# A change to a kernel

A Trainium2 kernel in raw Bass. Each change is traced through the code before it is run; then its result is given, and at the end why.

## The inputs

From the reference program:

~~~python
kernel_name = 'mk_early_fusion_embed_d1_tok_img1024_r4_af8871'
~~~

The reference program's inputs, by name, type and shape:

~~~text
x: float32 [32, 96, 96, 3]
x_txt: int32 [32, 32]
L0_tok_W_proj: float32 [256, 768]
L0_tok_b_proj: float32 [256]
L0_tok_pos_emb: float32 [36, 256]
L0_txt_weights: float32 [1026, 256]
L0_attn_W_x: float32 [512, 256]
L0_attn_b_x: float32 [512]
L0_attn_W_g: float32 [512, 256]
L0_attn_b_g: float32 [512]
L0_attn_conv_w: float32 [512, 1, 3]
L0_attn_conv_b: float32 [512]
L0_attn_A_raw: float32 [512, 16]
L0_attn_B_ssm: float32 [512, 16]
L0_attn_C_ssm: float32 [512, 16]
L0_attn_W_dt: float32 [512, 256]
L0_attn_b_dt: float32 [512]
L0_attn_W_out: float32 [256, 512]
L0_attn_b_out: float32 [256]
L0_attn_ln_g: float32 [256]
L0_attn_ln_b: float32 [256]
L0_ffn_router_w: float32 [4, 256]
L0_ffn_rn_g: float32 [256]
L0_ffn_rn_b: float32 [256]
L0_ffn_w1: float32 [4, 256, 512]
L0_ffn_ln_g: float32 [4, 512]
L0_ffn_ln_b: float32 [4, 512]
L0_ffn_w2: float32 [4, 512, 256]
L0_ffn_on_g: float32 [256]
L0_ffn_on_b: float32 [256]
~~~

## The kernel

This version passes the check below. Parts that the changes do not touch are left out, as marked.

~~~python
from contextlib import ExitStack
import concourse.bass as bass
from concourse import mybir
F32 = mybir.dt.float32
F32R = mybir.dt.float32r
I32 = mybir.dt.int32
ALU = mybir.AluOpType
ACT = mybir.ActivationFunctionType
AX = mybir.AxisListType.X
P = 128
def build_kernel(nc, ins, out):
    B, IMG, _, CH = ins["x"].shape
    LT = ins["x_txt"].shape[1]
    D, PD = ins["L0_tok_W_proj"].shape
    PS = 16
    HP = IMG // PS
    LI = HP * HP
    L = LI + LT
    H, S = ins["L0_attn_A_raw"].shape
    E, _, HF = ins["L0_ffn_w1"].shape
    N = L * B
    NT = N // P
    TPT = P // B
    NTI = LI // TPT
    DC, HC = D // P, H // P
    EPS = 1e-5
    BLOCKS = [(n, min(512, N - n)) for n in range(0, N, 512)]
    NB = len(BLOCKS)
    GB = B // 2
    ROWS = GB * HP
    CK = PD // P
    KT = CK // 2
    PWC = PS * CH
    NH0 = NT - NTI
    QN, QH = 16, H // HC // 16
    QC = QH * HC
    stack = ExitStack()
    with stack:
        def sb(name, shape, dt=F32):
            return stack.enter_context(nc.sbuf_tensor(name, shape, dt))
        sems = {}
        def sem(name):
            if name not in sems:
                sems[name] = stack.enter_context(nc.semaphore(name))
            return sems[name]
        ident = sb("ident", [P, P])
        vec = sb("vec", [P, 52])
        cw = sb("cw", [P, HC, 3])
        rowid = sb("rowid", [P, 1])
        mv0 = sb("mv0", [P, NT, 2])
        sd0 = sb("sd0", [P, NT])
        rs0 = sb("rs0", [P, NT])
        nmr0 = sb("nmr0", [P, NT])
        bst = sb("bst", [P, 6])
        bst1 = sb("bst1", [P, 2, 6])
        bst2 = sb("bst2", [P, 2, 6])
        bst3 = sb("bst3", [P, 2, 6])
        mv1 = sb("mv1", [P, NT, 2])
# ... lines 59 to 99 left out
        def at(name, shape, offset, dt=F32):
            return nc.alloc_sbuf_tensor_at(name, shape, dt, offset=offset)
        def size(*shape):
            n = 4
            for s in shape:
                n *= s
            return (n + 63) // 64 * 64
        def place(start, end, *wanted):
            got = []
            for name, shape, *dt in wanted:
                got.append(at(name, shape, start, *dt))
                start += size(*shape[1:])
            assert start <= end, (wanted[-1][0], start, end)
            return got
# ... lines 114 to 120 left out
        TOP = nc.sbuf_usable_end
        xT_hi, xT_lo = place(R1, R2, ("xT_hi", [P, DC, N], F32R), ("xT_lo", [P, DC, N], F32R))
        y = at("y", [P, H // HC, L], R1)
        WT = place(R2, R3, *[(f"WT{w}_{v}", [P, DC, H], F32R) for w in ("dt", "x", "g") for v in ("hi", "lo")])
        WT = [WT[0:2], WT[2:4], WT[4:6]]
# ... lines 126 to 131 left out
        ur, hb, gb0 = place(R3, R4, ("ur", [P, 2, N + 2 * B]), ("hb", [P, 2, N]), ("gb0", [P, N]))
# ... lines 133 to 152 left out
        gb = [gb0, gb1]
# ... lines 154 to 166 left out
        h0d = nc.dram_tensor("h0_spill", [NT, P, D], F32).ap()
        kpd = nc.dram_tensor("ssm_kernels", [QN, 2 * L - 1, QC], F32).ap()
        bank = [stack.enter_context(nc.psum_tensor(f"bank{i}", [P, 512], F32)) for i in range(8)]
# ... lines 170 to 172 left out
        def rows(name):
            a = ins[name]
            while len(a.shape) > 1:
                a = a.rearrange("a b -> (a b)")
            return a.rearrange("(r p) -> r p", p=P)
        def vecs(name):
            first = 0
            for n in VECS:
                count = rows(n).shape[0]
                if n == name:
                    return first, count
                first += count
        VECS = ["L0_attn_b_x", "L0_attn_b_g", "L0_attn_b_dt", "L0_attn_conv_b", "L0_ffn_rn_g", "L0_ffn_rn_b"]
        NV = sum(rows(n).shape[0] for n in VECS)
        bx0, bg0, bdt0, cb0, rng0, rnb0 = (vecs(n)[0] for n in VECS)
        state = lambda n: ins[n].rearrange("(c p) s -> p c s", p=P)
        TILE_ORDER = list(range(NTI, NT)) + list(range(NTI))
        BLOCK_ORDER = [3, 4, 0, 1, 2]
        H0_OUT = [(0, NH0), (NH0, NH0 + 3), (NH0 + 3, NH0 + 6), (NH0 + 6, NT)]
        def ready_tiles(nb):
            t0, t1 = BLOCKS[nb][0] // P, (BLOCKS[nb][0] + BLOCKS[nb][1]) // P
            return 1 + max(TILE_ORDER.index(t) for t in range(t0, t1))
        PREP = [("pos", 0), ("pos", 1), ("vec",)] + [("wp", c) for c in range(0, CK, 2)]
        IMAGES = [("img", half, g, wp) for g in range(2) for wp in range(HP) for half in range(2)]
        WEIGHTS = [("w", w, dc) for w in range(3) for dc in range(DC)]
        A_RING = PREP + IMAGES + WEIGHTS
        LAST_IMAGES = (len(PREP) + len(IMAGES) - 2, len(PREP) + len(IMAGES) - 1)
        def a_reader(q):
            kind = A_RING[q][0]
            if kind == "img":
                return "act" if q % 2 else "dve"
            return "act" if kind == "wp" else "dve"
        def a_read(q):
            who = a_reader(q)
            return who, sum(a_reader(k) == who for k in range(q + 1))
        A_STEPS = [("ring", q) for q in range(len(PREP))]
# ... lines 209 to 217 left out
        FB = [list(range(i, min(i + 2, NT))) for i in range(0, NT, 2)]
        PAIR0 = {1: 0, 2: 3, 3: 5}
        EXPERTS = [("hid", 0, 0), ("hid", 0, 1), ("hid", 1, 0), ("hid", 1, 1), ("w2", 0), ("hid", 2, 0), ("hid", 2, 1),
                   ("w2", 1), ("hid", 3, 0), ("hid", 3, 1), ("w2", 2), ("w2", 3)]
        BESIDE = [["x2"], [], ["x2T0", "x2T1"], ["z00"], ["z10"], ["z01"], ["z11"], ["std", "+yT0"],
# ... lines 223 to 236 left out
        PROLOGUE = {(-2, 7): [("gram", 0)], (-2, 8): [("gram", 1)], (-2, 9): [("gram", 2)], (-2, 10): [("gram", 3)],
                    (-1, 2): [("w2split", 0)], (0, 3): [("w2split", 1)]}
        F_STEPS = []
# ... lines 240 to 244 left out
                if b >= 1 and n in (1, 2):
                    F_STEPS.append((f"fin{(1, 2).index(n) + 1}", b - 1))
                if b >= 0 and n == 2:
                    F_STEPS.append(("route3", b))
        F_STEPS += [("fin1", len(FB) - 1), ("fin2", len(FB) - 1)]
        AUX = [s for s in F_STEPS if s[0] in ("yT", "out", "x2T", "z0", "z1", "stdT", "gram")]
        C_STEPS = [("proj", 0), ("proj", 1), ("turn", 0), ("proj", 2), ("turn", 1), ("proj", 3), ("kernels",), ("turn", 2),
                   ("turn", 3)]
        KERNEL_SUMS = {("turn", 0): [0], ("turn", 1): [1, 2], (3, 1): [3]}
        MIX_LAG = 3
        def reached(nb, lag):
            n0, w = BLOCKS[nb]
            return max(0, n0 - lag * B), (N if nb == NB - 1 else n0 + w - lag * B)
        C_RING = []
        for step in C_STEPS:
            if step[0] == "kernels":
                C_RING.append(("kT",))
            if step[0] == "turn":
                C_RING += [("uT", step[1], k) for k in range(B // 4)]
        def c_reader(q):
            if C_RING[q][0] != "uT":
                return "dve"
            _, j, k = C_RING[q]
            return "act" if (k < 3, True, k % 2 == 0, k % 2 == 0)[j] else "dve"
        def c_read(q):
            who = c_reader(q)
            return who, sum(c_reader(k) == who for k in range(q + 1))
        G_RING = [("rw",), ("cbc",), ("wo", 0), ("wo", 1)] + [("w1T", e, k) for e in range(E) for k in range(2)]
        BEHIND = {15: [0], 19: [1], 29: [2, 3]}
        GRAM = [(0, 0, 1.0), (1, 0, 2.0), (1, P, 1.0)]
        AUX = G_RING + AUX
        AUX_READ = {"yT": "aux_read_dve", "stdT": "aux_read_act", "out": "aux_read_dve", "x2T": "logits",
                    "z0": "aux_read_dve", "z1": "aux_read_dve", "gram": "aux_read_dve", "rw": "aux_read_dve",
                    "cbc": "aux_read_dve", "wo": "aux_read_dve"}
        def reader(job):
            if job[0] == "w1T":
                return ("aux_read_act", "aux_read_dve")[job[2]]
            return AUX_READ[job[0]]
        def aux_read(q):
            name = reader(AUX[q])
            return name, sum(reader(j) == name for j in AUX[:q + 1])
        def hid_job(b, e, k):
            return (b * E + e) * 2 + k
        def store(eng, i):
            if i < 0:
                return
            eng.wait_ge(sem("result"), i + 1)
            src = acc[:, i // 2 % 2, i % 2, :]
            eng.dma_start(out[:, TPT * i:TPT * (i + 1), :].rearrange("b t d -> t b d"), src).then_inc(
                sem(f"out_stored{i % 4}"), 16)
        def h0_out(eng):
            for n in range(len(H0_OUT)):
                eng.wait_ge(sem(f"h0_stored{n}"), 32 if n == len(H0_OUT) - 1 else 16)
        def split3(pe, out_ap, a_hi, a_lo, b_hi, b_lo, start, stop):
            pe.matmul(out_ap, a_hi, b_hi, start=start, stop=False)
            pe.matmul(out_ap, a_hi, b_lo, start=False, stop=False)
            return pe.matmul(out_ap, a_lo, b_hi, start=False, stop=stop)
        def copy_b(act, o, i, bias):
            return act.activation(o, i, ACT.Identity, bias=bias)
        def log1p(act, q):
            w = BLOCKS[BLOCK_ORDER[q // HC]][1]
            act.wait_ge(sem("dt_exp"), q + 1)
            act.activation(spt[:, q % 4, 0:w], spt[:, q % 4, 0:w], ACT.Ln, bias=onec[:]).then_inc(sem("dt_ln"), 1)
        def patches(ps, half, g, wp):
            dst = patchT[:].rearrange("p c (hp wp) b -> p c hp wp b", wp=HP)[
                :, half * KT:(half + 1) * KT, :, wp, g * GB:(g + 1) * GB]
            return dst, ps[:, 0:KT * ROWS].rearrange("p (k b hp) -> p k hp b", k=KT, hp=HP)
        def mix(dve, c):
            j, (a, b) = c // NB, reached(c % NB, 2)
            dve.wait_ge(sem("gated"), c + 1)
            h = hb[:, j % 2, a:b]
            dve.tensor_tensor(h, h, ur[:, j % 2, B + a:B + b], ALU.add).then_inc(sem("mixed"), 1)
        def turned(eng, j, who, behind=()):
            for k in range(B // 4):
                q = C_RING.index(("uT", j, k))
                if c_reader(q) != who:
                    continue
                eng.wait_ge(sem("c_ps"), q + 1)
                dst = U2[:, j, :, 4 * k:4 * k + 4]
                src = bank[4 + q % 4][0:L, :].rearrange("p (b h) -> p h b", b=4)
                ins_ = (eng.activation(dst, src, ACT.Identity) if who == "act" else eng.tensor_copy(dst, src))
                ins_.then_inc(sem(f"c_read_{who}"), 1)
                for c in behind[:1]:
                    mix(eng, c)
                behind = behind[1:]
            for c in behind:
                mix(eng, c)
        Z_ORDER = [s for s in F_STEPS if s[0] in ("z0", "z1")]
        def z_count(kind, i):
            return Z_ORDER.index((kind, i)) + 1
        def var_count(kind, i):
            return 2 * z_count(kind, i)
        def spread(a, w):
            return a.rearrange("p (t o) -> p t o", o=1).broadcast_to([P, w, E])
        block = stack.enter_context(nc.Block())
        @block.sync
        def _(sp):
# ... lines 342 to 354 left out
            for n, (m0, m1) in enumerate(H0_OUT):
# ... lines 356 to 366 left out
                if n == 0:
                    for k in range(2):
                        sp.dma_start(bcs[:, k], state(("L0_attn_B_ssm", "L0_attn_C_ssm")[k])).then_inc(sem("bcs_in"), 16)
                    sp.dma_start(cw[:], ins["L0_attn_conv_w"].rearrange("(c p) o k -> p c (o k)", p=P)).then_inc(
                        sem("cw_in"), 16)
                    for t, name in ((bout_b, "L0_attn_b_out"), (lng_b, "L0_attn_ln_g"), (lnb_b, "L0_attn_ln_b"),
# ... lines 373 to 380 left out
            sp.wait_ge(sem("zrow_stored"), 64)
            sp.dma_start(kpd[:, 0:L, :].rearrange("q k c -> k q c"),
                         kt[:].rearrange("k q j h -> k q (j h)")).then_inc(sem("kernels_stored"), 16)
            sp.wait_ge(sem("kernels_stored"), 16)
            sp.dma_start(rwt[:], ins["L0_ffn_router_w"]).then_inc(sem("router_in"), 16)
            for q in range(QN):
                if q == 0:
                    sp.wait_ge(sem("kernel_sum"), HC)
                if q == 2:
                    sp.wait_ge(sem("gated"), HC * NB)
                if q >= 3:
                    sp.wait_ge(sem("ssm_mm"), 2 * (q - 2))
                src = bass.AP(kpd.tensor, kpd.offset + q * (2 * L - 1) * QC, [[QC, L], [1, L * QC]])
                sp.dma_start(Tb[q % 3][:].rearrange("s t c -> s (t c)"), src).then_inc(sem(f"toep_in{q % 3}"), 16)
                if q == 2:
                    sp.wait_ge(sem("g_mm"), HC * NB)
                if 2 <= q < 2 + E:
                    sp.dma_start(w1c[:, q - 2], ins["L0_ffn_w1"][q - 2].rearrange("(c p) h -> p c h", p=P)).then_inc(
                        sem("w1_in"), 16)
                if q == 2 + E:
                    sp.dma_start(gfb[:], ins["L0_ffn_ln_g"].partition_broadcast(P)).then_inc(sem("gfb_in"), 16)
                    sp.wait_ge(sem("c_ps"), len(C_RING))
                    for n in range(3):
                        sp.dma_start(lb12[n * E:(n + 1) * E, :], ins["L0_ffn_ln_b"]).then_inc(sem("lb_in"), 16)
# ... lines 405 to 423 left out
        def _(pool):
# ... lines 425 to 428 left out
            pool.iota(rowid[:], pattern=[[0, 1]], base=0, channel_multiplier=1,
                      allow_small_or_imprecise_dtypes=True).then_inc(sem("consts"), 1)
            pool.iota(tf[:, 7, :], pattern=[[1, LT]], base=0, channel_multiplier=0,
                      allow_small_or_imprecise_dtypes=True).then_inc(sem("consts"), 1)
            pool.memset(zrow[:], 0.0).then_inc(sem("zrow"), 1)
            pool.memset(epsc[:], EPS).then_inc(sem("consts"), 1)
            pool.memset(onec[:], 1.0).then_inc(sem("consts"), 1)
            pool.iota(kio[:], pattern=[[-1, L]], base=L - 1, channel_multiplier=0,
                      allow_small_or_imprecise_dtypes=True).then_inc(sem("consts"), 1)
            pool.iota(eid[:], pattern=[[1, E]], base=0, channel_multiplier=0,
                      allow_small_or_imprecise_dtypes=True).then_inc(sem("consts"), 1)
            pool.memset(m12[:], 0.0).then_inc(sem("m12"), 1)
            for n in range(3):
# ... lines 442 to 450 left out
                               pattern=[[0, 1]], channel_multiplier=-1).then_inc(sem("mAB"), 1)
            pool.wait_ge(sem("adt"), 1)
            pool.wait_ge(sem("consts"), 6)
            h0_out(pool)
            pool.wait_ge(sem("zrow_stored"), 64)
            for j in range(HC):
                pool.tensor_tensor(Eb[:, j], adt[:, j].rearrange("p (o s) -> p o s", o=1).broadcast_to([P, L, S]),
                                   kio[:].rearrange("p (k o) -> p k o", o=1).broadcast_to([P, L, S]),
                                   ALU.mult).then_inc(sem("exponent"), 1)
            for c in range(HC * NB):
                j, (a, b) = c // NB, reached(c % NB, 2)
                pool.wait_ge(sem("conv"), c + 1)
                mid = ur[:, j % 2, B + a:B + b]
                pool.tensor_tensor(mid, mid, hb[:, j % 2, a:b], ALU.subtract).then_inc(sem("u_minus_h"), 1)
                pool.wait_ge(sem("u_minus_h"), c + 1)
                pool.wait_ge(sem("gate"), c + 1)
                pool.tensor_tensor(mid, mid, gb[j % 2][:, a:b], ALU.mult).then_inc(sem("gated"), 1)
            pool.wait_ge(sem("w1g_mult"), DC)
            pool.memset(Bst[:].bitcast(F32), 0.0).then_inc(sem("std_zero"), 1)
            pool.wait_ge(sem("g_ps"), 4)
            pool.memset(stdT[:].bitcast(F32), 0.0).then_inc(sem("std_zero"), 1)
            linked = [0]
            def link(ins_):
                linked[0] += 1
                ins_.then_inc(sem("pool_link"), 1)
                pool.wait_ge(sem("pool_link"), linked[0])
            def row_inputs(i):
                pool.wait_ge(sem(f"h0_back{i % 2}"), 16 * (i // 2 + 1))
                pool.wait_ge(sem("nmr0"), 1)
                if i >= 2:
                    pool.wait_ge(sem("r1"), i - 1)
                pool.tensor_scalar(xb[:, i % 2, :], h0r[:, i % 2, :], rs0[:, i:i + 1], nmr0[:, i:i + 1],
                                   ALU.mult, ALU.add).then_inc(sem("xb0"), 1)
                pool.wait_ge(sem("xb0"), i + 1)
                pool.wait_ge(sem("rows_in"), 80)
                pool.tensor_tensor(xb[:, i % 2, :], xb[:, i % 2, :], bout_b[:], ALU.add).then_inc(sem("xb"), 1)
                pool.tensor_tensor(h0r[:, i % 2, :], h0r[:, i % 2, :], lnb_b[:], ALU.add).then_inc(sem("h0b"), 1)
            row_inputs(0)
            for kind, *rest in F_STEPS:
# ... lines 490 to 492 left out
                elif kind == "x2T":
                    pool.wait_ge(sem("x2"), i + 1)
                    pool.tensor_tensor(h1[:, i, :], h1[:, i, :], onb_b[:], ALU.add).then_inc(sem("h1b"), 1)
                elif kind == "route2":
                    t0, t1 = FB[i][0], FB[i][-1] + 1
# ... lines 498 to 500 left out
                    for d in range(1, E):
                        o = PAIR0[d]
                        pool.tensor_tensor(pr[:, :, o:o + E - d], g[:, :, d:E], g[:, :, 0:E - d], ALU.subtract).then_inc(
                            sem("pair"), 1)
                    pool.wait_ge(sem("pair"), 3 * (i + 1))
# ... lines 506 to 524 left out
                elif kind == "fin2":
                    for n, t in enumerate(FB[i]):
# ... lines 527 to 529 left out
                        pool.wait_ge(sem("h1b"), t + 1)
                        pool.tensor_tensor(a, a, h1[:, t, :], ALU.add).then_inc(sem("result"), 1)
        @block.tensor
        def _(pe):
            def project_dt(q):
                nb, j = BLOCK_ORDER[q // HC], q % HC
                n0, w = BLOCKS[nb]
                pe.wait_ge(sem("xT"), ready_tiles(nb))
                if q >= 4:
                    pe.wait_ge(sem("dt_read"), q - 3)
# ... lines 540 to 549 left out
            for step in A_STEPS:
                if step[0] == "ring":
                    q = step[1]
                    kind, *rest = A_RING[q]
                    if q >= 4:
                        who, n = a_read(q - 4)
                        pe.wait_ge(sem(f"a_read_{who}"), n)
                    ps = bank[q % 4]
                    if kind == "vec":
# ... lines 559 to 585 left out
                elif step[0] == "a1":
# ... lines 587 to 595 left out
                    else:
                        pe.wait_ge(sem("posb"), 2)
                        for q in LAST_IMAGES:
                            who, n = a_read(q)
                            pe.wait_ge(sem(f"a_read_{who}"), n)
                        for c in range(CK):
                            pe.matmul(ps, patchT[:, c, TPT * i:TPT * (i + 1), :].rearrange("p t b -> p (t b)"),
# ... lines 603 to 616 left out
                    project_dt(step[1])
            for q in range(2, HC * NB):
                project_dt(q)
            ring = 0
            for step in C_STEPS:
                if step[0] == "proj":
                    j = step[1]
                    for nb, (n0, w) in enumerate(BLOCKS):
                        c = j * NB + nb
                        for wt, first, done, read in ((1, 0, "u_mm", "ur"), (2, 2, "g_mm", "gate")):
                            if c >= 2:
                                pe.wait_ge(sem(read), c - 1)
                            for dc in range(DC):
                                mm = split3(pe, bank[first + c % 2][:, 0:w], WT[wt][0][:, dc, j * P:(j + 1) * P],
                                            WT[wt][1][:, dc, j * P:(j + 1) * P], xT_hi[:, dc, n0:n0 + w],
                                            xT_lo[:, dc, n0:n0 + w], dc == 0, dc == DC - 1)
                            mm.then_inc(sem(done), 1)
                    continue
                count = 1 if step[0] == "kernels" else B // 4
                for k in range(count):
                    if ring >= 4:
                        who, n = c_read(ring - 4)
                        pe.wait_ge(sem(f"c_read_{who}"), n)
                    ps = bank[4 + ring % 4]
                    if step[0] == "kernels":
# ... lines 642 to 644 left out
                    else:
                        j = step[1]
                        if j == 0:
                            pe.wait_ge(sem("dt_read"), HC * NB)
                        pe.wait_ge(sem("mixed"), NB * (j + 1))
                        for b in range(4 * k, 4 * k + 4):
                            mm = pe.transpose(ps[0:L, (b % 4) * P:(b % 4 + 1) * P],
                                              hb[:, j % 2, :].rearrange("p (t b) -> p t b", b=B)[:, :, b], ident[:])
                    mm.then_inc(sem("c_ps"), 1)
                    ring += 1
            pe.wait_ge(sem("ur"), HC * NB)
            pe.wait_ge(sem("gate"), HC * NB)
            for q in (len(C_RING) - 2, len(C_RING) - 1):
                who, n = c_read(q)
                pe.wait_ge(sem(f"c_read_{who}"), n)
            aux = 0
            def aux_bank():
                nonlocal aux
                if aux >= 4:
                    name, n = aux_read(aux - 4)
                    pe.wait_ge(sem(name), n)
                aux += 1
                return bank[4 + (aux - 1) % 4]
# ... lines 668 to 695 left out
            for v in range(2 * QN):
                q = v // 2
                pe.wait_ge(sem(f"toep_in{q % 3}"), 16 * (q // 3 + 1))
                if v >= 4:
                    pe.wait_ge(sem("y_dve" if v % 2 else "y_act"), (v - 4) // 2 + 1)
                for k in range(4):
                    hq = 4 * v + k
# ... lines 703 to 810 left out
        def _(act):
# ... lines 812 to 815 left out
            def copy(o, i):
                return act.activation(o, i, ACT.Identity)
# ... lines 818 to 821 left out
            act.wait_ge(sem("consts"), 6)
            act.activation(atmp[:], atmp[:], ACT.Ln, bias=onec[:]).then_inc(sem("a_ln"), 1)
            for step in A_STEPS:
                if step[0] == "ring":
# ... lines 826 to 850 left out
                elif kind == "a3":
                    act.wait_ge(sem("mv0"), m + 1)
                    act.activation(sd0[:, i:i + 1], mv0[:, i, 1:2], ACT.Sqrt, bias=epsc[:]).then_inc(sem("sd0"), 1)
                elif kind == "a4":
                    act.wait_ge(sem("xT_ps"), m + 1)
# ... lines 856 to 865 left out
            for step in C_STEPS:
                if step[0] == "proj":
                    j = step[1]
                    if j == 0:
                        act.wait_ge(sem("ur_pads"), 2)
                    for nb, (n0, w) in enumerate(BLOCKS):
                        c = j * NB + nb
                        act.wait_ge(sem("u_mm"), c + 1)
                        if j >= 2:
                            act.wait_ge(sem("mixed"), NB * (j - 1))
                        copy_b(act, ur[:, j % 2, B + n0:B + n0 + w], bank[c % 2][:, 0:w], vec[:, bx0 + j:bx0 + j + 1]
                               ).then_inc(sem("ur"), 1)
                        act.wait_ge(sem("g_mm"), c + 1)
                        if j >= 2:
                            act.wait_ge(sem("gated"), NB * (j - 1))
                        if j == 1:
                            act.wait_ge(sem("zrow_stored"), 64)
                            h0_out(act)
                        act.activation(gb[j % 2][:, n0:n0 + w], bank[2 + c % 2][:, 0:w], ACT.Sigmoid,
                                       bias=vec[:, bg0 + j:bg0 + j + 1]).then_inc(sem("gate"), 1)
                        a, b = reached(nb, 1)
                        act.wait_ge(sem("ur"), c + 1)
                        act.wait_ge(sem("cw_in"), 16)
                        if j >= 2:
                            act.wait_ge(sem("c_ps"), 1 + max(q for q, r in enumerate(C_RING) if r[0:2] == ("uT", j - 2)))
                        act.activation(hb[:, j % 2, a:b], ur[:, j % 2, B + a:B + b], ACT.Identity, scale=cw[:, j, 1:2],
                                       bias=vec[:, cb0 + j:cb0 + j + 1]).then_inc(sem("h_init"), 1)
                elif step[0] == "turn":
                    turned(act, step[1], "act")
                if step == ("turn", 0):
                    act.wait_ge(sem("adt"), 1)
                    act.activation(wmix[:], adt[:], ACT.Exp).then_inc(sem("a_d"), 1)
                    for j in range(HC):
                        act.wait_ge(sem("exponent"), j + 1)
                        act.activation(Eb[:, j], Eb[:, j], ACT.Exp).then_inc(sem("powers"), 1)
            for v in range(0, 2 * QN, 2):
# ... lines 902 to 919 left out
            for kind, *rest in F_STEPS:
# ... lines 921 to 930 left out
                elif kind == "gram":
                    n = AUX.index((kind, i))
                    act.wait_ge(sem("gram_mm"), i + 1)
                    for dc, c0, times in GRAM:
                        act.activation(G_hi[:, dc, i * D + c0:i * D + c0 + P],
                                       bank[4 + n % 4][:, dc * D + c0:dc * D + c0 + P], ACT.Identity,
                                       scale=times).then_inc(sem("G_hi"), 1)
                elif kind == "w2split":
                    act.wait_ge(sem("w2_in"), 16)
                    es = slice(2 * i, 2 * i + 2)
                    copy(w2_hi[:, es], w2raw[:, es]).then_inc(sem("w2_hi"), 1)
                elif kind == "ln1":
                    ts = slice(FB[i][0], FB[i][-1] + 1)
                    act.wait_ge(sem("mv1"), ts.stop)
                    act.activation(sd1[:, ts], mv1[:, ts, 1], ACT.Sqrt, bias=epsc[:]).then_inc(sem("sd1"), 1)
                elif kind == "x2":
                    ts = slice(FB[i][0], FB[i][-1] + 1)
                    act.wait_ge(sem("mv2"), ts.stop)
                    act.activation(sd2[:, ts], mv2[:, ts, 1], ACT.Sqrt, bias=epsc[:]).then_inc(sem("sd2"), 1)
                elif kind == "x2T":
                    if i % 2 == 0:
                        ts = slice(i, FB[i // 2][-1] + 1)
                        act.wait_ge(sem("v2n"), i // 2 + 1)
                        act.activation(rs2r[:, ts], v2n[:, ts], ACT.Sqrt, bias=epsc[:]).then_inc(sem("sdr"), 1)
                    act.wait_ge(sem("x2T_ps"), i + 1)
                    if i == 0:
# ... lines 957 to 960 left out
                elif kind == "std":
                    ts = slice(FB[i][0], FB[i][-1] + 1)
                    act.wait_ge(sem("var_ok"), ts.stop)
                    act.activation(stdE[:, ts, :], varE[:, ts, :], ACT.Sqrt, bias=epsc[:], scale=1.0 / HF).then_inc(
                        sem("stdE"), 1)
                elif kind == "stdT":
# ... lines 967 to 987 left out
                elif kind == "fin2":
                    ts = slice(FB[i][0], FB[i][-1] + 1)
                    act.wait_ge(sem("mv3"), ts.stop)
                    act.activation(sd3[:, ts], mv3[:, ts, 1], ACT.Sqrt, bias=epsc[:]).then_inc(sem("sd3"), 1)
        @block.vector
        def _(dve):
            linked = [0]
            def link(ins_):
                linked[0] += 1
                ins_.then_inc(sem("dve_link"), 1)
                dve.wait_ge(sem("dve_link"), linked[0])
            def mark(ins_):
                linked[0] += 1
                ins_.then_inc(sem("dve_link"), 1)
                return linked[0]
            def need(n):
                dve.wait_ge(sem("dve_link"), n)
            def signal(ins_, name, n):
                ins_.then_inc(sem(name), 1)
                dve.wait_ge(sem(name), n)
# ... lines 1008 to 1023 left out
            dve.wait_ge(sem("araw_in"), 16)
            dve.tensor_scalar(atmp[:], araw[:], 40.0, None, ALU.min).then_inc(sem("a_capped"), 1)
            dve.tensor_copy(sel[:], ident[0:LI, 0:LI].rearrange("p (t o) -> p t o", o=1).broadcast_to([LI, LI, B])
                            ).then_inc(sem("posb"), 1)
            dve.wait_ge(sem("pos_in"), 32)
            dve.tensor_tensor(posb[:], posb[:], bpb[:], ALU.add).then_inc(sem("posb"), 1)
            for step in A_STEPS:
                if step[0] == "ring":
# ... lines 1032 to 1037 left out
                    if kind == "vec":
                        dve.tensor_copy(vec[:, 0:NV], ps[:, 0:NV]).then_inc(sem("a_read_dve"), 1)
                    elif kind == "pos":
                        k = rest[0]
# ... lines 1042 to 1068 left out
                elif kind == "a4":
                    dve.wait_ge(sem("xT_hi"), m + 1)
                    dve.tensor_tensor(xT_lo[:, :, i * P:(i + 1) * P],
                                      bank[6 + m % 2][:, 0:D].rearrange("p (c n) -> p c n", c=DC),
                                      xT_hi[:, :, i * P:(i + 1) * P].bitcast(F32), ALU.subtract).then_inc(sem("xT"), 1)
            dve.wait_ge(sem("xT_ps"), NT)
            for q in range(HC * NB + 2):
                if q < HC * NB:
                    w, j = BLOCKS[BLOCK_ORDER[q // HC]][1], q % HC
                    dve.wait_ge(sem("dt_mm"), q + 1)
                    dve.tensor_scalar(spt[:, q % 4, 0:w], bank[4 + q % 4][:, 0:w], vec[:, bdt0 + j:bdt0 + j + 1], 40.0,
                                      ALU.add, ALU.min).then_inc(sem("dt_capped"), 1)
                if q >= 2:
                    k = q - 2
# ... lines 1083 to 1091 left out
            link(dve.tensor_scalar(amat[:], amat[:], -1.0, None, ALU.mult))
            dve.wait_ge(sem("dt_read"), HC * NB)
            link(dve.reduce_sum(dt1[:], dts[:], AX))
            link(dve.tensor_scalar(dtc[:], dt1[:], 1.0 / N, 0.001, ALU.mult, ALU.max))
            link(dve.tensor_scalar(dt1[:], dtc[:], 2.0, None, ALU.min))
            dve.tensor_tensor(adt[:], amat[:], dt1[:].rearrange("p (c o) -> p c o", o=1).broadcast_to([P, HC, S]),
                              ALU.mult).then_inc(sem("adt"), 1)
            dve.wait_ge(sem("x"), NT)
            dve.scalar_tensor_tensor(nmr0[:], mv0[:, :, 0], -1.0, rs0[:], ALU.mult, ALU.mult).then_inc(sem("nmr0"), 1)
            dve.wait_ge(sem("a_ps"), len(A_RING))
            for k in range(2):
                dve.memset(ur[:, k].rearrange("p (a c) -> p a c", c=B)[:, ::N // B + 1, :], 0.0).then_inc(
                    sem("ur_pads"), 1)
            def kernel_sum(j):
                if j == 0:
                    link(dve.tensor_scalar(winv[:], amat[:], 1e-6, None, ALU.add))
                    link(dve.reciprocal(winv[:], winv[:]))
                    dve.wait_ge(sem("a_d"), 1)
                    link(dve.scalar_tensor_tensor(wmix[:], wmix[:], 1.0, winv[:], ALU.subtract, ALU.mult))
                    dve.wait_ge(sem("bcs_in"), 32)
                    link(dve.tensor_tensor(wmix[:], wmix[:], bcs[:, 0], ALU.mult))
                    link(dve.tensor_tensor(wmix[:], wmix[:], bcs[:, 1], ALU.mult))
                dve.wait_ge(sem("powers"), j + 1)
                signal(dve.tensor_tensor(Eb[:, j], Eb[:, j],
                                         wmix[:, j].rearrange("p (o s) -> p o s", o=1).broadcast_to([P, L, S]),
                                         ALU.mult), "power_w", j + 1)
                dve.reduce_sum(Kk[:, j, :], Eb[:, j], AX).then_inc(sem("kernel_sum"), 1)
            for step in C_STEPS:
                if step[0] == "proj":
                    j = step[1]
                    for nb in range(NB):
                        c, (a, b) = j * NB + nb, reached(nb, 1)
                        dve.wait_ge(sem("h_init"), c + 1)
                        if nb == NB - 1:
                            dve.wait_ge(sem("ur_pads"), 2)
                        u, h = ur[:, j % 2], hb[:, j % 2, a:b]
                        link(dve.scalar_tensor_tensor(h, u[:, a:b], cw[:, j, 0:1], h, ALU.mult, ALU.add))
                        dve.scalar_tensor_tensor(h, u[:, 2 * B + a:2 * B + b], cw[:, j, 2:3], h, ALU.mult, ALU.add
                                                 ).then_inc(sem("conv"), 1)
                        for k in KERNEL_SUMS.get((j, nb), []):
                            kernel_sum(k)
                        if c >= MIX_LAG:
                            mix(dve, c - MIX_LAG)
                elif step[0] == "turn":
                    last = range(HC * NB - MIX_LAG, HC * NB) if step[1] == HC - 2 else ()
                    turned(dve, step[1], "dve", last)
                    for k in KERNEL_SUMS.get(step, []):
                        kernel_sum(k)
                else:
                    q = C_RING.index(("kT",))
                    dve.wait_ge(sem("c_ps"), q + 1)
                    dve.tensor_copy(kt[:].rearrange("k q j h -> k j q h"),
                                    bank[4 + q % 4][0:L, :].rearrange("k (j q h) -> k j q h", j=HC, h=QH)).then_inc(
                                        sem("kt_ready"), 1)
                    dve.wait_ge(sem("kt_ready"), 1)
                    dve.sem_inc(sem("c_read_dve"), 1)
            for v in range(1, 2 * QN, 2):
# ... lines 1149 to 1155 left out
                if v in (11, 13, 15, 17):
                    e = (v - 11) // 2
                    for dc in range(DC):
                        k = e * DC + dc
                        dve.tensor_scalar(w1c[:, e, dc, :], w1c[:, e, dc, :], w1m[:, k:k + 1], None, ALU.add).then_inc(
                            sem("w1_centred"), 1)
                if v == 17:
# ... lines 1163 to 1166 left out
                    for dc in range(DC):
                        dve.tensor_copy(zjunk[:, 0, dc * P:(dc + 1) * P],
                                        vec[:, rnb0 + dc:rnb0 + dc + 1].broadcast_to([P, P])).then_inc(
                                            sem("rnb_spread"), 1)
                        link(dve.tensor_scalar(rg[:, dc, :], rwT[:, dc, :], vec[:, rng0 + dc:rng0 + dc + 1], None,
                                               ALU.mult))
                    signal(dve.tensor_copy(rg_hl[:, :, 0, :], rg[:]), "router_split", 1)
                    dve.tensor_tensor(rg_hl[:, :, 1, :], rg[:], rg_hl[:, :, 0, :].bitcast(F32), ALU.subtract).then_inc(
                        sem("router_split"), 1)
                if v in (19, 21):
# ... lines 1177 to 1185 left out
                if v in (25, 27):
                    dc = (v - 25) // 2
                    dve.wait_ge(sem("w1g_hi"), dc + 1)
                    dve.tensor_tensor(w1g_lo[:, :, dc, :], w1p[:, :, dc, :], w1g_hi[:, :, dc, :].bitcast(F32),
                                      ALU.subtract).then_inc(sem("w1g_split"), 1)
                if v == 29:
                    dve.wait_ge(sem("lb_in"), 48)
# ... lines 1193 to 1199 left out
                    for k in range(E):
                        dve.tensor_scalar(Bst[0:3 * E, k, :], lb12[:], m12[:, k:k + 1], None, ALU.mult).then_inc(
                            sem("Bst"), 1)
            for k in range(2):
                js = slice(2 * k, 2 * k + 2)
                dve.wait_ge(sem("Wo_hi"), k + 1)
                dve.tensor_tensor(Wo_lo[:, js, :].rearrange("p j d -> p (j d)"), bank[4 + G_RING.index(("wo", k)) % 4][:],
                                  Wo_hi[:, js, :].rearrange("p j d -> p (j d)").bitcast(F32), ALU.subtract).then_inc(
                                      sem("aux_read_dve"), 1)
            for q in range(4, len(G_RING)):
# ... lines 1210 to 1214 left out
            for kind, *rest in F_STEPS:
                i = rest[0]
                if kind == "gram":
                    ps = bank[4 + AUX.index((kind, i)) % 4]
                    dve.wait_ge(sem("G_hi"), len(GRAM) * (i + 1))
                    for dc, c0, times in GRAM:
                        cols = slice(i * D + c0, i * D + c0 + P)
                        dve.scalar_tensor_tensor(G_lo[:, dc, cols], ps[:, dc * D + c0:dc * D + c0 + P], times,
                                                 G_hi[:, dc, cols].bitcast(F32), ALU.mult, ALU.subtract).then_inc(
                                                     sem("G_lo"), 1)
                    dve.wait_ge(sem("G_lo"), len(GRAM) * (i + 1))
# ... lines 1226 to 1236 left out
                elif kind == "w2split":
                    dve.wait_ge(sem("w2_hi"), i + 1)
                    es = slice(2 * i, 2 * i + 2)
                    dve.tensor_tensor(w2_lo[:, es], w2raw[:, es], w2_hi[:, es].bitcast(F32), ALU.subtract).then_inc(
                        sem("w2_split"), 1)
                elif kind == "out":
# ... lines 1243 to 1247 left out
                elif kind == "ln1":
# ... lines 1249 to 1262 left out
                    for n, t in enumerate(tiles):
                        need(at_[n])
                        dve.wait_ge(sem("h0b"), t + 1)
                        dve.tensor_tensor(h1[:, t, :], rs[n], h0r[:, t % 2, :], ALU.add).then_inc(sem("h1"), 1)
                elif kind == "h1":
                    tiles = FB[i]
# ... lines 1269 to 1295 left out
                elif kind in ("z0", "z1"):
                    if kind == "z0":
# ... lines 1298 to 1305 left out
                        dve.scalar_tensor_tensor(lg[:, i, :], bank[4 + n % 4][:, D + E:D + 2 * E], rs2r[:, i:i + 1],
                                                 lg[:, i, :], ALU.mult, ALU.add).then_inc(sem("logits"), 1)
                    n = AUX.index((kind, i))
                    half = int(kind == "z1")
                    dve.wait_ge(sem("z_mm"), z_count(kind, i))
                    for k in range(2):
                        e, done = 2 * half + k, var_count(kind, i) - 2 + k
                        if done >= 2:
                            dve.wait_ge(sem("varE"), done - 1)
                        dve.tensor_tensor_reduce(zjunk[:, k], bank[4 + n % 4][:, k * D:(k + 1) * D], x2s[:, i % 2, :],
                                                 1.0, 0.0, ALU.mult, ALU.add, varE[:, i, e:e + 1]).then_inc(
# ... lines 1317 to 1384 left out
def kernel(**inputs):
# ... lines 1386 to 1390 left out
    for name, value in inputs.items():
        a = _np.ascontiguousarray(value)
        arrays[f"in_{name}_dram"] = a
        ins[name] = nc.dram_tensor(f"in_{name}_dram", a.shape, mybir.dt.from_np(a.dtype), kind="ExternalInput").ap()
    batch, seq = inputs["x"].shape[0], 36 + inputs["x_txt"].shape[1]
    out = nc.dram_tensor("out_0_dram", (batch, seq, inputs["L0_tok_W_proj"].shape[0]), F32, kind="ExternalOutput").ap()
# ... lines 1397 to 1400 left out
~~~

## The check

Each version is built for the chip and then run in the instruction-level simulator with its race detector on. The run must end, and the outputs must be finite and agree with the reference within bounds. A version can fail by a data race, a semaphore race, a deadlock, NaN or inf, wrong values, a read of memory that it has not written, or a refusal by the build. The simulator fills memory that was never written with NaN and refuses most reads of bytes that still belong to an earlier tile.

## Change 1, to the kernel above

~~~diff
--- before.py
+++ after.py
@@ -46,6 +46,9 @@
         ident = sb("ident", [P, P])
         vec = sb("vec", [P, 52])
         cw = sb("cw", [P, HC, 3])
+        ncw = sb("ncw", [P, HC, 3])
+        vb = sb("vb", [P, HC])
+        nbg = sb("nbg", [P, HC])
         rowid = sb("rowid", [P, 1])
         mv0 = sb("mv0", [P, NT, 2])
         sd0 = sb("sd0", [P, NT])
@@ -251,7 +254,6 @@
         C_STEPS = [("proj", 0), ("proj", 1), ("turn", 0), ("proj", 2), ("turn", 1), ("proj", 3), ("kernels",), ("turn", 2),
                    ("turn", 3)]
         KERNEL_SUMS = {("turn", 0): [0], ("turn", 1): [1, 2], (3, 1): [3]}
-        MIX_LAG = 3
         def reached(nb, lag):
             n0, w = BLOCKS[nb]
             return max(0, n0 - lag * B), (N if nb == NB - 1 else n0 + w - lag * B)
@@ -265,7 +267,7 @@
             if C_RING[q][0] != "uT":
                 return "dve"
             _, j, k = C_RING[q]
-            return "act" if (k < 3, True, k % 2 == 0, k % 2 == 0)[j] else "dve"
+            return "act" if j < HC - 1 or k % 2 == 0 else "dve"
         def c_read(q):
             who = c_reader(q)
             return who, sum(c_reader(k) == who for k in range(q + 1))
@@ -309,12 +311,7 @@
             dst = patchT[:].rearrange("p c (hp wp) b -> p c hp wp b", wp=HP)[
                 :, half * KT:(half + 1) * KT, :, wp, g * GB:(g + 1) * GB]
             return dst, ps[:, 0:KT * ROWS].rearrange("p (k b hp) -> p k hp b", k=KT, hp=HP)
-        def mix(dve, c):
-            j, (a, b) = c // NB, reached(c % NB, 2)
-            dve.wait_ge(sem("gated"), c + 1)
-            h = hb[:, j % 2, a:b]
-            dve.tensor_tensor(h, h, ur[:, j % 2, B + a:B + b], ALU.add).then_inc(sem("mixed"), 1)
-        def turned(eng, j, who, behind=()):
+        def turned(eng, j, who):
             for k in range(B // 4):
                 q = C_RING.index(("uT", j, k))
                 if c_reader(q) != who:
@@ -324,11 +321,6 @@
                 src = bank[4 + q % 4][0:L, :].rearrange("p (b h) -> p h b", b=4)
                 ins_ = (eng.activation(dst, src, ACT.Identity) if who == "act" else eng.tensor_copy(dst, src))
                 ins_.then_inc(sem(f"c_read_{who}"), 1)
-                for c in behind[:1]:
-                    mix(eng, c)
-                behind = behind[1:]
-            for c in behind:
-                mix(eng, c)
         Z_ORDER = [s for s in F_STEPS if s[0] in ("z0", "z1")]
         def z_count(kind, i):
             return Z_ORDER.index((kind, i)) + 1
@@ -457,14 +449,6 @@
                 pool.tensor_tensor(Eb[:, j], adt[:, j].rearrange("p (o s) -> p o s", o=1).broadcast_to([P, L, S]),
                                    kio[:].rearrange("p (k o) -> p k o", o=1).broadcast_to([P, L, S]),
                                    ALU.mult).then_inc(sem("exponent"), 1)
-            for c in range(HC * NB):
-                j, (a, b) = c // NB, reached(c % NB, 2)
-                pool.wait_ge(sem("conv"), c + 1)
-                mid = ur[:, j % 2, B + a:B + b]
-                pool.tensor_tensor(mid, mid, hb[:, j % 2, a:b], ALU.subtract).then_inc(sem("u_minus_h"), 1)
-                pool.wait_ge(sem("u_minus_h"), c + 1)
-                pool.wait_ge(sem("gate"), c + 1)
-                pool.tensor_tensor(mid, mid, gb[j % 2][:, a:b], ALU.mult).then_inc(sem("gated"), 1)
             pool.wait_ge(sem("w1g_mult"), DC)
             pool.memset(Bst[:].bitcast(F32), 0.0).then_inc(sem("std_zero"), 1)
             pool.wait_ge(sem("g_ps"), 4)
@@ -623,7 +607,7 @@
                     j = step[1]
                     for nb, (n0, w) in enumerate(BLOCKS):
                         c = j * NB + nb
-                        for wt, first, done, read in ((1, 0, "u_mm", "ur"), (2, 2, "g_mm", "gate")):
+                        for wt, first, done, read in ((1, 0, "u_mm", "v_init"), (2, 2, "g_mm", "gate")):
                             if c >= 2:
                                 pe.wait_ge(sem(read), c - 1)
                             for dc in range(DC):
@@ -652,7 +636,7 @@
                                               hb[:, j % 2, :].rearrange("p (t b) -> p t b", b=B)[:, :, b], ident[:])
                     mm.then_inc(sem("c_ps"), 1)
                     ring += 1
-            pe.wait_ge(sem("ur"), HC * NB)
+            pe.wait_ge(sem("v_init"), HC * NB)
             pe.wait_ge(sem("gate"), HC * NB)
             for q in (len(C_RING) - 2, len(C_RING) - 1):
                 who, n = c_read(q)
@@ -875,21 +859,17 @@
                             act.wait_ge(sem("mixed"), NB * (j - 1))
                         copy_b(act, ur[:, j % 2, B + n0:B + n0 + w], bank[c % 2][:, 0:w], vec[:, bx0 + j:bx0 + j + 1]
                                ).then_inc(sem("ur"), 1)
+                        if j >= 2:
+                            act.wait_ge(sem("c_ps"), 1 + max(q for q, r in enumerate(C_RING) if r[0:2] == ("uT", j - 2)))
+                        act.wait_ge(sem("conv_consts"), 3)
+                        act.activation(hb[:, j % 2, n0:n0 + w], bank[c % 2][:, 0:w], ACT.Identity, scale=ncw[:, j, 1:2],
+                                       bias=vb[:, j:j + 1]).then_inc(sem("v_init"), 1)
                         act.wait_ge(sem("g_mm"), c + 1)
-                        if j >= 2:
-                            act.wait_ge(sem("gated"), NB * (j - 1))
                         if j == 1:
                             act.wait_ge(sem("zrow_stored"), 64)
                             h0_out(act)
                         act.activation(gb[j % 2][:, n0:n0 + w], bank[2 + c % 2][:, 0:w], ACT.Sigmoid,
-                                       bias=vec[:, bg0 + j:bg0 + j + 1]).then_inc(sem("gate"), 1)
-                        a, b = reached(nb, 1)
-                        act.wait_ge(sem("ur"), c + 1)
-                        act.wait_ge(sem("cw_in"), 16)
-                        if j >= 2:
-                            act.wait_ge(sem("c_ps"), 1 + max(q for q, r in enumerate(C_RING) if r[0:2] == ("uT", j - 2)))
-                        act.activation(hb[:, j % 2, a:b], ur[:, j % 2, B + a:B + b], ACT.Identity, scale=cw[:, j, 1:2],
-                                       bias=vec[:, cb0 + j:cb0 + j + 1]).then_inc(sem("h_init"), 1)
+                                       bias=nbg[:, j:j + 1], scale=-1.0).then_inc(sem("gate"), 1)
                 elif step[0] == "turn":
                     turned(act, step[1], "act")
                 if step == ("turn", 0):
@@ -1098,6 +1078,13 @@
                               ALU.mult).then_inc(sem("adt"), 1)
             dve.wait_ge(sem("x"), NT)
             dve.scalar_tensor_tensor(nmr0[:], mv0[:, :, 0], -1.0, rs0[:], ALU.mult, ALU.mult).then_inc(sem("nmr0"), 1)
+            dve.wait_ge(sem("cw_in"), 16)
+            dve.tensor_scalar(nbg[:], vec[:, bg0:bg0 + HC], -1.0, None, ALU.mult).then_inc(sem("conv_consts"), 1)
+            link(dve.tensor_scalar(ncw[:], cw[:], -1.0, None, ALU.mult))
+            link(dve.tensor_scalar(ncw[:, :, 1], cw[:, :, 1], -1.0, 1.0, ALU.mult, ALU.add))
+            dve.sem_inc(sem("conv_consts"), 1)
+            link(dve.tensor_tensor(vb[:], vec[:, bx0:bx0 + HC], ncw[:, :, 1], ALU.mult))
+            dve.tensor_tensor(vb[:], vb[:], vec[:, cb0:cb0 + HC], ALU.subtract).then_inc(sem("conv_consts"), 1)
             dve.wait_ge(sem("a_ps"), len(A_RING))
             for k in range(2):
                 dve.memset(ur[:, k].rearrange("p (a c) -> p a c", c=B)[:, ::N // B + 1, :], 0.0).then_inc(
@@ -1121,20 +1108,19 @@
                     j = step[1]
                     for nb in range(NB):
                         c, (a, b) = j * NB + nb, reached(nb, 1)
-                        dve.wait_ge(sem("h_init"), c + 1)
+                        dve.wait_ge(sem("v_init"), c + 1)
+                        dve.wait_ge(sem("gate"), c + 1)
                         if nb == NB - 1:
                             dve.wait_ge(sem("ur_pads"), 2)
-                        u, h = ur[:, j % 2], hb[:, j % 2, a:b]
-                        link(dve.scalar_tensor_tensor(h, u[:, a:b], cw[:, j, 0:1], h, ALU.mult, ALU.add))
-                        dve.scalar_tensor_tensor(h, u[:, 2 * B + a:2 * B + b], cw[:, j, 2:3], h, ALU.mult, ALU.add
-                                                 ).then_inc(sem("conv"), 1)
+                        u, v = ur[:, j % 2], hb[:, j % 2, a:b]
+                        link(dve.scalar_tensor_tensor(v, u[:, a:b], ncw[:, j, 0:1], v, ALU.mult, ALU.add))
+                        link(dve.scalar_tensor_tensor(v, u[:, 2 * B + a:2 * B + b], ncw[:, j, 2:3], v, ALU.mult, ALU.add))
+                        link(dve.tensor_tensor(v, v, gb[j % 2][:, a:b], ALU.mult))
+                        dve.tensor_tensor(v, u[:, B + a:B + b], v, ALU.subtract).then_inc(sem("mixed"), 1)
                         for k in KERNEL_SUMS.get((j, nb), []):
                             kernel_sum(k)
-                        if c >= MIX_LAG:
-                            mix(dve, c - MIX_LAG)
                 elif step[0] == "turn":
-                    last = range(HC * NB - MIX_LAG, HC * NB) if step[1] == HC - 2 else ()
-                    turned(dve, step[1], "dve", last)
+                    turned(dve, step[1], "dve")
                     for k in KERNEL_SUMS.get(step, []):
                         kernel_sum(k)
                 else:
~~~

### Trace

1. The hunks, in order.
 - New SBUF tensors: `ncw` [P,HC,3], `vb` [P,HC], `nbg` [P,HC].
 - `MIX_LAG` is deleted.
 - `c_reader`: uT with j < HC-1 goes to act; for the last j, even k to act and odd k to dve.
 - `mix` is deleted, and `turned` loses `behind`.
 - Pool: the loop over `HC * NB` is removed, and with it the increments of `u_minus_h` and `gated` and the waits on `conv`, `u_minus_h` and `gate`.
 - PE: bank 0/1 reuse and the tail wait move from `ur` to `v_init`.
 - ACT: writes `ur`, then `hb` from the bank (`v_init`), then `gb` with negated scale and bias. It drops the waits on `gated`, `ur` and `cw_in`.
 - DVE: computes the constants (`conv_consts`, 3 increments).
 - DVE proj: two taps, a multiply by `gb`, and a subtract that increments `mixed`.

2. Sizes. `seq = 36 + ...` gives LI=36, HP=6. `BLOCK_ORDER = [3, 4, 0, 1, 2]` gives NB=5, and the four-entry tuple in the old `c_reader` gives HC=4. HC*NB is therefore 20. The three new tensors add 48+16+16 bytes per partition, too little to form a space question.

3. Is the algebra the same? The old result is h + g(u-h). The new `gb` is sigmoid(-(x+bg)) = 1-g. `v_init` gives ncw1*(u-bx) + vb, with ncw1 = 1-c1 and vb = bx*ncw1 - cb, which is (1-c1)u - cb. Adding -c0 and -c2 times the neighbours gives u-h. Then u - (u-h)(1-g) = gu + (1-g)h. The values agree.

4. Constants. `nbg` increments to 1. Both `ncw` writes go through `link`, so the overwrite of column 1 is ordered after the first write; `sem_inc` then makes 2. `vb` is written under `link`, then overwritten with the third increment. ACT waits for 3, a value that needs all the increments. Its pointer operands `ncw[:, j, 1:2]`, `vb[:, j:j + 1]` and `nbg[:, j:j + 1]` are [P,1] SBUF operands, which an ACTIVATE takes. DVE's own reads of `ncw` follow its `link` waits. `cw` is guarded by `cw_in` 16.

5. Can ACT and DVE wait on each other at the start? ACT at c=0 already waited for `ur_pads` 2, and the constants precede those memsets on DVE, so `conv_consts` is reached earlier. DVE at c=0 needs `v_init` 1 and `gate` 1, and ACT issues both without waiting for DVE's proj work. No cycle here.

6. Ranges. `reached(0,1)` is 0 to 512-B. The right tap reads `ur` up to column B+512, exactly what block 0 wrote. A middle block starts at n0-B, whose `hb` and `gb` columns came from the previous block. The last block ends at N and uses the pad. ACT's next `v_init` writes columns from n0+w, beyond DVE's b = n0+w-B, so there is no overlap.

7. Reuse at j>=2. `ur` and `gb` are rewritten after `act.wait_ge(sem("mixed"), NB * (j - 1))`: at j=2 that is 5, and the fifth `mixed` follows every linked read of slot 0. `hb` is rewritten after the `c_ps` of the j-2 transposes. The deleted `gated` wait on ACT is thus covered by `mixed`.

8. DVE reads `ur` after `v_init`, no longer through a wait on `ur`. Both are ACT instructions, the `ur` copy first. The Trainium skill calls ScalarE's queue strict FIFO, but does not state completion order for ACT as it does for matmuls. PE's reuse of bank c%2 rests on the same pair: `v_init` is the second reader. This remains a small open risk. `hb[:, 1]` is also first written before the j==1 waits on `zrow_stored` and `h0_out`; the layout beside it is left out, so nothing is claimed.

9. The ring. For j=0..2 all uT reads are on act; for j=3 they are split by k parity. `c_read` and `turned` both use `c_reader`, so the counts stay consistent. PE's turn j waits for `mixed` 5(j+1); DVE gives 20 by the end of proj 3, ahead of ("turn", 3). This closes.

10. Which waits still name the semaphores that lost their producer? `conv`, `u_minus_h` and `h_init` have no printed waiter left. `gated` has one, in SP's Toeplitz loop, which no hunk touches: `if q == 2:` followed by `sp.wait_ge(sem("gated"), HC * NB)`. The only printed increment of `gated` was in the Pool loop, `ALU.mult).then_inc(sem("gated"), 1)`, twenty times. That loop is deleted, and no added line increments `gated`; the new final subtract increments `mixed`. The old total of 20 equalled the loop's own count, and `mix` waited for `gated` at c+1, so a hidden second producer would have broken that pairing.

11. Following the wait. SP passes q=0 on `kernel_sum` 4, loads `Tb[0]`, then loads `Tb[1]` at q=1. At q=2 it needs `gated` >= 20 while the value is 0. `toep_in2` never reaches 16. PE runs v=0..3, then at v=4 (q=2) stops at `pe.wait_ge(sem(f"toep_in{q % 3}"), 16 * (q // 3 + 1))`. The y readers and everything in F_STEPS that needs y follow it. SP also never issues `w1_in`, `gfb_in` or `lb_in`. No other engine can release SP.

12. Weighing. The stop at q=2 is certain on every schedule, since a wait for 20 stands on a semaphore that nothing raises. The ACT ordering in step 8 would be met earlier, but it is only possible, and a FIFO engine makes it unlikely to be reported. The expected first failure is a hang: SP stuck on `gated`, with PE behind it on `toep_in2`.

Verdict before the run: it deadlocks (chance of passing: 3 in 100).

### Result

The version deadlocked.

~~~text
DeadlockException: Deadlock detected!
simulate(): machine quiescent with 24 timeline(s) still parked — deadlock:
  core 0 I-191: parked on SemWait { wait: SyncWait { sync_type: semaphore, id: 128, ant_name: Some("gated"), wait_mode: sem_ge_imm, wait_value: Some(20), wait_reg: None }, receive_overhead_ns: 0 }
  core 0 I-2032: parked on SemWait { wait: SyncWait { sync_type: semaphore, id: 129, ant_name: Some("toep_in2"), wait_mode: sem_ge_imm, wait_value: Some(16), wait_reg: None }, receive_overhead_ns: 12 }
  core 0 I-355: parked on SemWait { wait: SyncWait { sync_type: semaphore, id: 139, ant_name: Some("w1g_mult"), wait_mode: sem_ge_imm, wait_value: Some(2), wait_reg: None }, receive_overhead_ns: 35 }
  core 0 I-5973: parked on SemWait { wait: SyncWait { sync_type: semaphore, id: 132, ant_name: Some("ssm_mm"), wait_mode: sem_ge_imm, wait_value: Some(5), wait_reg: None }, receive_overhead_ns: 8 }
[cut]
~~~

## Trying a fix

Steps 10 and 11 found this fault: I-191 is SP's wait for `gated` 20, and I-2032 is PE's wait for `toep_in2` 16. The repair needs the new last use of `gb`, `ur` and `hb` in proj: `mixed`, which reaches `HC * NB`. The message is cut.

~~~diff
--- before.py
+++ after.py
@@ -380,5 +380,5 @@
                     sp.wait_ge(sem("kernel_sum"), HC)
                 if q == 2:
-                    sp.wait_ge(sem("gated"), HC * NB)
+                    sp.wait_ge(sem("mixed"), HC * NB)
                 if q >= 3:
                     sp.wait_ge(sem("ssm_mm"), 2 * (q - 2))
~~~

DVE raises `mixed` once per block, 20 in all, and none of them needs an SP load from q=2 on, so SP passes and loads `Tb[2]`. The twentieth comes after every gate multiply, so it covers what `gated` guarded. Remaining risks are a left-out wait on a removed semaphore, the reliance on ACT completion order from step 8, and the earlier first write of `hb[:, 1]`. None of these looks likely. Chance of passing: 83 in 100.

The patched version passed the check.

The run confirms that no stuck wait remains and that the outputs agree; it was not run on a chip. The patch cures the fault and keeps the whole change. SP now also waits for the last block's subtract, one DVE instruction after the last read of `gb`. The other place to mend is DVE's multiply by `gb`: `signal` in place of `link` could raise `gated` there, with SP's line left alone.

## Why change 1 failed

A wait for a count that no instruction raises cannot end; the rule comes from the code. Before the change, Pool's loop protected SP's line: it raised the awaited semaphore once per block, on the multiply that read `gb`. Which buffer SP's wait guards is in left-out lines. A chip would hang too, since the same wait is in its instruction stream (not run).

The trace in hindsight. The forecast was right, and steps 10 and 11 decided it; both hold. The patched version keeps ACT's order of `ur` and `v_init` and the earlier write of `hb[:, 1]`, so the checker accepts both points of step 8; the chip is not settled by that. The remark on `hb[:, 1]` named left-out layout lines and claimed nothing from them. Step 11 did not name Pool's `w1g_mult` wait, though it did say `w1_in` is never issued.

To carry over. When a change deletes the block that increments a semaphore, search every engine's stream for waits on that name, including streams the diff does not touch, and, for each wait that still guards something, either move it to an event that still happens and implies the same thing, or raise the name at such an event.
